# A change to a kernel

A Trainium2 kernel in raw Bass. Each change is traced through the code before it is run; then its result is given, and at the end why.

## The inputs

From the reference program:

~~~python
kernel_name = 'mk_lm_tower_d1_tok_ids512_r4_09cfe0'
~~~

The reference program's inputs, by name, type and shape:

~~~text
x: int32 [16, 256]
L0_tok_W: float32 [128, 50257]
L0_tok_b: float32 [128]
L0_attn_omega: float32 [128]
L0_attn_log_gamma: float32 [128]
L0_attn_dt: float32 []
L0_attn_W_psi: float32 [256, 128]
L0_attn_b_psi: float32 [256]
L0_attn_W_phi: float32 [256, 128]
L0_attn_b_phi: float32 [256]
L0_attn_W_bs: float32 [128, 128]
L0_attn_b_bs: float32 [128]
L0_attn_W_btx: float32 [128, 128]
L0_attn_b_btx: float32 [128]
L0_attn_W_bth: float32 [128, 256]
L0_attn_b_bth: float32 [128]
L0_attn_w_gate: float32 [1, 128]
L0_attn_b_gate: float32 [1]
L0_attn_tau: float32 [1]
L0_attn_beta: float32 [1]
L0_attn_mimo_w: float32 [16, 8, 8]
L0_attn_band_idx: int32 [4, 32]
L0_ffn_Ws: float32 [128, 8]
L0_ffn_bs: float32 [8]
L0_ffn_W1: float32 [8, 128, 512]
L0_ffn_b1: float32 [8, 512]
L0_ffn_W2: float32 [8, 512, 128]
L0_ffn_b2: float32 [8, 128]
~~~

## The kernel

This version passes the check below. Parts that the changes do not touch are left out, as marked.

~~~python
from contextlib import ExitStack
import numpy as np
import concourse.bass as bass
from concourse import mybir
ALU = mybir.AluOpType
ACT = mybir.ActivationFunctionType
AX = mybir.AxisListType
F32 = mybir.dt.float32
I32 = mybir.dt.int32
BF16 = mybir.dt.bfloat16
P = 128
BATCH, SEQ, D = 16, 256, 128
T = BATCH * SEQ
TILES = T // P
GT = 4
GN = GT * P
GB = GN // SEQ
G = T // GN
BANDS = 4
BW = D // BANDS
E = 8
# ... lines 22 to 24 left out
DUMMY = E * REGION
SLOTS = TILES + E
RC = D + 4
# ... lines 28 to 43 left out
def lm_tower(nc, ids, emb, emb_b, wcat, vecs, band, gate_ws, gate_bs, w1, b1, w2, b2, out):
    sorted_rows = nc.dram_tensor("sorted_rows", [DUMMY + P, RC], F32, kind="Internal").ap()
    out_rows = out.rearrange("b l d -> (b l) d")
    with ExitStack() as ctx:
        def sb(name, shape, dt=F32):
            return ctx.enter_context(nc.sbuf_tensor(name, shape, dt))
        def sem(name):
            return ctx.enter_context(nc.semaphore(name))
        bank = [ctx.enter_context(nc.psum_tensor(f"bank{i}", [P, 512], F32)) for i in range(8)]
        idx = sb("idx", [P, TILES], I32)
        embb = sb("embb", [P, D])
        W = sb("W", [P, NW, P])
# ... lines 56 to 63 stand in the diff
        w2s = sb("w2s", [P, E, FC * D])
        b1s = sb("b1s", [P, E, F])
        b2s = sb("b2s", [P, E, D])
        kv = sb("kv", [P, 9])
        ident = sb("ident", [P, P])
        upper = sb("upper", [P, P])
        ones = sb("ones", [P, P])
        upper16 = sb("upper16", [P, P], BF16)
        ones16 = sb("ones16", [P, P], BF16)
        iota_p = sb("iota_p", [P, 1])
        iota_t = sb("iota_t", [P, SEQ])
        tab = sb("tab", [P, 3, SEQ])
        decay = sb("decay", [P, 2 * GB, SEQ])
        selz = sb("selz", [P, 3, 3 * BANDS])
        selw = sb("selw", [P, 2 * NROW - NSUM_W])
        sel5 = selw[:, NROW - NSUM_W:NROW]
        selT = sb("selT", [3 * BANDS, 2, P])
# ... lines 81 to 87 stand in the diff
        padrow = sb("padrow", [P, RC])
        rows_buf = sb("rows_buf", [P, SLOTS * RC])
        feat = rows_buf[:, 0:TILES * D].rearrange("p (a b) -> p a b", b=D)
        xr = rows_buf[:, :].rearrange("p (a b) -> p a b", b=RC)
        bnz = sb("bnz", [P, 2, GT, 6])
        mvz = sb("mvz", [P, 2, GT, 2])
        zs = sb("zs", [P, 4, 2, GT])
        zout = sb("zout", [P, 2, 3, GT])
        xn = sb("xn", [P, GT, D])
# ... lines 97 to 103 left out
        ga = sb("ga", [P, GN])
        wg = sb("wg", [P, GN])
        u = sb("u", [P, 2, GN])
        g_s = sb("g_s", [P, 2, GN])
        spun = sb("spun", [P, 4, GN])
        hpad = sb("hpad", [P, 2 * GB, SEQ + 2])
        fir = sb("fir", [P, 2, GN])
# ... lines 111 to 116 stand in the diff
        bt_ = sb("bnd_t", [P, 20, GT, 2, BANDS])
        t12 = sb("t12", [P, GT, 3 * BANDS])
        t12T = turned[0:3 * BANDS, :]
# ... lines 120 to 126 stand in the diff
        x2 = sb("x2", [P, GT, D])
        x2T = sb("x2T", [P, GN])
        lg = sb("lg", [P, GT, E])
        lt = sb("lt", [P, 4, GT, E])
        ex = sb("ex", [P, GT, E])
        oh = sb("oh", [P, GT, E], BF16)
        lm = sb("lm", [P, 4, GT])
        pos = sb("pos", [P, 3, GT, E])
        posi = sb("posi", [P, 2, GT], I32)
        base = sb("base", [P, 2, E])
        mp = sb("mp", [P, 8, E])
        mcmp = fir[:, 0, 0:E * TILES].rearrange("p (a b) -> p a b", b=TILES)
        mcmp2 = fir[:, 1, 0:SLOTS * E].rearrange("p (a b) -> p a b", b=E)
        mt = sb("mt", [P, 7, SLOTS])
        iota_s = sb("iota_s", [P, SLOTS])
        plan = sb("plan", [P, 2 * SLOTS + E], I32)
        hb, hg, hT = rot[:, 0:2, :], rot[:, 2:4, :], u[:, :, :]
        y2, y2T, yb, yo = (g_s[:, r, c:c + 2 * P].rearrange("p (a b) -> p a b", b=P)
                           for r in range(2) for c in (0, 2 * P))
        tick = sb("tick", [P, 1])
        yid = sb("yid", [P, 2, 1], I32)
        names = (
            "idx_in embb_in vecs_in setup_in weights_in gathered0 gathered1 "
            "pads_made iotas_made consts_made angles_made lgam_exp decay_log tables_made sel_made sel_turned setup_made "
            "z_stats z_var z_seed z_factors xn_made h_made xn_turned xT_made "
            "psi_proj psi_read gate_proj gate_exp gate_made bs_proj bs_read sp1_made w1_made spun_made "
# ... lines 153 to 159 stand in the diff
            "pool_steps act_steps dve_steps f_act_steps").split()
        S = {n: sem(n) for n in names}
        class Steps:
            def __init__(self, eng, name):
                self.eng, self.sem, self.n = eng, S[name], 0
            def go(self, ins):
                self.n += 1
                ins.then_inc(self.sem, 1)
            def wait(self):
                self.eng.wait_ge(self.sem, self.n)
            def __call__(self, ins):
                self.go(ins)
                self.wait()
        def wait(eng, name, n):
            if n > 0:
                eng.wait_ge(S[name], min(n, G))
        def bc(ap, axis, shape):
            return ap.unsqueeze(axis).broadcast_to(shape)
# ... lines 178 to 184 left out
        def at(buf, i):
            if isinstance(i, int):
                return buf[:, i, :]
            return buf[:, bass.ds(i, 1), :].rearrange("p a b -> p (a b)")
        def expert(eng, t):
            return eng.value_load(plan[0:1, t:t + 1] if isinstance(t, int) else plan[0:1, bass.ds(t, 1)],
                                  min_val=0, max_val=E - 1)
# ... lines 192 to 209 left out
        def _(sp):
            sp.dma_start(idx[:, :], ids).then_inc(S["idx_in"], 16)
            sp.dma_start(embb[:, :], emb_b).then_inc(S["embb_in"], 16)
            sp.dma_start(vec[:, :], vecs).then_inc(S["vecs_in"], 16)
            sp.dma_start(bandi[:, :], band).then_inc(S["vecs_in"], 16)
            sp.dma_start(W[:, :, :], wcat).then_inc(S["setup_in"], 16)
            sp.dma_start(gws[:, :], gate_ws).then_inc(S["setup_in"], 16)
            sp.dma_start(gbs[:, :], gate_bs).then_inc(S["setup_in"], 16)
            for g, (to, src) in enumerate(((w1s, w1), (w2s, w2), (b1s, b1), (b2s, b2))):
                sp.wait_ge(S["H_made"], g + 1)
                sp.dma_start(to[:, :, :], src).then_inc(S["weights_in"], 16)
            sp.wait_ge(S["pads_made"], 1)
            sp.dma_start(sorted_rows[DUMMY:DUMMY + P, :], padrow[:, :]).then_inc(S["padded"], 16)
            sp.wait_ge(S["pads_planned"], 1)
            for e in range(E):
                r = sp.value_load(plan[0:1, 2 * SLOTS + e:2 * SLOTS + e + 1], min_val=0, max_val=DUMMY - P)
# ... lines 226 to 233 stand in the diff
            for k in range(DEPTH):
                load(k, k)
            with sp.Fori(DEPTH, SLOTS - DEPTH + 1, DEPTH) as t:
                for k in range(DEPTH):
                    sp.wait_ge(S[f"rows_in{k}"], (16 // DEPTH) * t)
                    sp.sem_inc(S["rows_ready"], 1)
                    load(t + k, k)
            for k in range(DEPTH):
                sp.wait_ge(S[f"rows_in{k}"], 16 * (SLOTS // DEPTH))
                sp.sem_inc(S["rows_ready"], 1)
            for k in range(2):
                sp.wait_ge(S[f"put{k}"], 16 * SLOTS // 2)
        @block.gpsimd
        def _(pool):
# ... lines 248 to 250 left out
            def gather(g):
                for t in range(g * GT, (g + 1) * GT):
                    pool.indirect_dma_start(
                        out=feat[:, t, :], out_offset=None, in_=emb,
                        in_offset=bass.IndirectOffsetOnAxis(ap=idx[:, t:t + 1], axis=0),
# ... lines 256 to 260 left out
            step(pool.iota(iota_p[:, :], pattern=[[0, 1]], base=0, channel_multiplier=1, **kw))
# ... lines 262 to 266 left out
            step(pool.affine_select(out=ident[:, :], in_=ident[:, :], compare_op=ALU.not_equal, fill=1.0,
                                    base=0, pattern=[[-1, P]], channel_multiplier=1))
            pool.iota(iota_t[:, :], pattern=[[1, SEQ]], base=0, channel_multiplier=0, **kw)\
# ... lines 270 to 274 left out
            def z_squares(g):
                pool.wait_ge(S["z_stats"], g + 1)
                step(tt(za[:, 0, :], mean(g), mean(g), ALU.mult))
                step(tt(za[:, 0, :], za[:, 0, :], var(g), ALU.add))
                step(ts(zv[:, 0, :], za[:, 0, :], float(D), NORM_EPS2, ALU.mult, ALU.max))
                step(ts(zv[:, 1, :], zv[:, 0, :], LN_EPS, 0.0, ALU.mult, ALU.add))
                tt(zv[:, 1, :], zv[:, 1, :], var(g), ALU.add).then_inc(S["z_var"], 1)
            def z_factors(g):
                p = g % 2
                pool.wait_ge(S["z_seed"], g + 1)
# ... lines 285 to 295 left out
            mB, rB = bc(m, 3, full), bc(r, 3, full)
            def bands_a(g):
# ... lines 298 to 302 left out
                step(ts(m, st[:, :, 0:2, BANDS], 1.0 / D, 0.0, ALU.mult, ALU.add))
                step(ts(v, st[:, :, 2:4, BANDS], 1.0 / D, 0.0, ALU.mult, ALU.add))
# ... lines 305 to 309 left out
                step(tt(Q, q, bc(bq[:, :, :], 1, full), ALU.add))
# ... lines 311 to 347 left out
            def bands_b(g):
# ... lines 349 to 353 left out
                tt(e4[:, 0, :, :], e4[:, 0, :, :], bc(lns[:, 1, :], 2, [P, GT, BANDS]), ALU.subtract)\
# ... lines 355 to 357 left out
                step(tt(fn, al, bc(ck, 2, full), ALU.mult))
# ... lines 359 to 361 left out
                if g >= 1:
                    pool.wait_ge(S["t12_turned"], g)
                step(ts(t12[:, :, 0:BANDS], fn[:, :, 0, :], 1.0, 0.0, ALU.mult, ALU.add))
                step(ts(t12[:, :, BANDS:2 * BANDS], fn[:, :, 1, :], -1.0, 0.0, ALU.mult, ALU.add))
                tt(t12[:, :, 2 * BANDS:], mf[:, :, 1, :], mf[:, :, 0, :], ALU.subtract).then_inc(S["t12_made"], 1)
            def scatter(g):
                p = g % 2
                pool.wait_ge(S["pos_made"], g + 1)
# ... lines 370 to 377 stand in the diff
            z_squares(0)
            next_gather(2)
            step(pool.memset(decay[:, :, :], 1.0))
            pool.memset(decay[:, :, 0:1], 0.0).then_inc(S["consts_made"], 1)
            z_factors(0)
            z_squares(1)
            step(pool.memset(hpad[:, :, :], 0.0))
            z_factors(1)
            step(pool.memset(upper[:, :], 1.0))
            step(pool.affine_select(out=upper[:, :], in_=upper[:, :], compare_op=ALU.is_gt, fill=0.0,
                                    base=0, pattern=[[1, P]], channel_multiplier=-1))
            step(pool.tensor_copy(upper16[:, :], upper[:, :]))
            step(pool.tensor_copy(ones16[:, :], ones[:, :]))
            step(pool.iota(iota_s[:, :], pattern=[[1, SLOTS]], base=0, channel_multiplier=0, **kw))
            step(pool.iota(tokid[:, :], pattern=[[P, TILES]], base=0, channel_multiplier=1, **kw))
            step(pool.iota(expb[:, :], pattern=[[REGION, E]], base=0, channel_multiplier=0, **kw))
            step(pool.iota(eights[:, :], pattern=[[-1, E]], base=E, channel_multiplier=0, **kw))
            step(pool.memset(base[:, 0, :], 0.0))
            step(pool.memset(padrow[:, :], 0.0))
            pool.memset(padrow[:, D + 3:D + 4], float(T)).then_inc(S["pads_made"], 1)
            z_squares(2)
            z_factors(2)
            next_gather(3)
# ... lines 401 to 414 stand in the diff
                    pool.wait_ge(S["put_ticks"], t)
                pool.wait_ge(S["y_made"], t + 1)
                tt(tick[:, :], ones[:, 0:1], ones[:, 0:1], ALU.mult).then_inc(S["put_ticks"], 1)
                pool.indirect_dma_start(
                    out=out_rows, out_offset=bass.IndirectOffsetOnAxis(ap=yid[:, k, :], axis=0),
                    in_=yo[:, k, :], in_offset=None, bounds_check=T - 1, oob_is_err=False,
                ).then_inc(S[f"put{k}"], 16)
# ... lines 422 to 427 left out
        def _(act):
            A = act.activation
            step = Steps(act, "act_steps")
            def seed(v, y, asked, done, g, bias=0.0):
                act.wait_ge(S[asked], g + 1)
                step(A(y, v, ACT.Ln, bias=bias))
                A(y, y, ACT.Exp, scale=-0.5).then_inc(S[done], 1)
            def z_seed(g):
                seed(zs[:, 1, :, :], zs[:, 2, :, :], "z_var", "z_seed", g)
            def z_rows(g):
                p = g % 2
                act.wait_ge(S["z_factors"], g + 1)
                wait(act, "xn_turned", g)
                f = tiles(feat, g)
                for j in range(GT):
                    last = A(xn[:, j, :], f[:, j, :], ACT.Identity, bias=zout[:, p, 2, j:j + 1],
                             scale=zout[:, p, 1, j:j + 1])
                    if j < GT - 1:
                        step.go(last)
                last.then_inc(S["xn_made"], 1)
                act.wait_ge(S["xn_made"], g + 1)
                step.wait()
                for j in range(GT):
                    last = A(f[:, j, :], f[:, j, :], ACT.Identity, scale=zout[:, p, 0, j:j + 1])
                    if j < GT - 1:
# ... lines 453 to 459 stand in the diff
                    last = A(x2[:, j, :], row[:, p, j, 0:D], ACT.Identity, bias=row[:, p, j, D + 1:D + 2],
                             scale=row[:, p, j, D:D + 1])
                    if j < GT - 1:
                        step.go(last)
                last.then_inc(S["x2_made"], 1)
            act.wait_ge(S["vecs_in"], 32)
            A(kv[:, K_T:K_T + 1], vec[:, C_LGAM:C_LGAM + 1], ACT.Exp).then_inc(S["lgam_exp"], 1)
            act.wait_ge(S["decay_log"], 1)
            A(kv[:, K_R:K_R + 1], kv[:, K_RL:K_RL + 1], ACT.Exp).then_inc(S["tables_made"], 1)
            act.wait_ge(S["angles_made"], 1)
            A(tab[:, 0:2, :], ang[:, :, :], ACT.Sin).then_inc(S["tables_made"], 1)
            A(tab[:, 2, :], ang[:, 0, :], ACT.Sin).then_inc(S["tables_made"], 1)
            def xT_copy(g):
                act.wait_ge(S["xn_turned"], g + 1)
                wait(act, "stats_sum", g - 3)
                A(xT[:, g % 4, :], bank[6][:, :], ACT.Copy).then_inc(S["xT_made"], 1)
            def gate_exp(g):
# ... lines 477 to 480 left out
                A(ga[:, :], bank[2][:, :], ACT.Exp, bias=kv[:, K_NBG:K_NBG + 1], scale=-1.0)\
                    .then_inc(S["gate_exp"], 1)
            def gate_rest(g):
# ... lines 484 to 487 left out
                step(A(gate[:, p, :], ga[:, :], ACT.Ln, bias=1.0))
                A(gate[:, p, :], gate[:, p, :], ACT.Exp, scale=-1.0).then_inc(S["gate_made"], 1)
            def softplus(g, k, proj, read, used, done, x, bias):
# ... lines 491 to 493 left out
                step.go(A(sp_m[:, k, :], x[:, :], ACT.Relu, bias=bias))
                A(sp_l[:, k, :], x[:, :], ACT.Abs, bias=bias).then_inc(S[read], 1)
                act.wait_ge(S[read], g + 1)
                step(A(sp_l[:, k, :], sp_l[:, k, :], ACT.Exp, scale=-1.0))
                A(sp_l[:, k, :], sp_l[:, k, :], ACT.Ln, bias=1.0).then_inc(S[done], 1)
            def exps4(g):
                act.wait_ge(S["logits4"], g + 1)
                A(e4[:, 1, :, :], e4[:, 0, :, :], ACT.Exp).then_inc(S["exps4"], 1)
                act.wait_ge(S["sum4"], g + 1)
                A(lns[:, 1, :], lns[:, 0, :], ACT.Ln).then_inc(S["lnsum4"], 1)
                act.wait_ge(S["log4"], g + 1)
                A(e4[:, 1, :, :], e4[:, 0, :, :], ACT.Exp).then_inc(S["soft4"], 1)
            act.preload_act_table_set("natural_log_exp_and_others")
            z_seed(0)
            z_rows(0)
            xT_copy(0)
            z_seed(1)
            z_rows(1)
            xT_copy(1)
            z_seed(2)
            for i in range(G + 5):
                if 0 <= i - 2 < G:
                    seed(bt_[:, 1, :, :, 0], bt_[:, 2, :, :, 0], "h_var", "h_seed", i - 2)
                if 0 <= i - 1 < G:
                    softplus(i - 1, 1, "bth_proj", "bth_read", "w2_made", "sp2_made", bank[6], kv[:, K_BT:K_BT + 1])
                if 0 <= i - 2 < G:
# ... lines 520 to 545 stand in the diff
                    A(turned[:, :], bank[7][0:NROW, :], ACT.Copy).then_inc(S["sums_copied"], 1)
                    act.wait_ge(S["stats_turned"], g + 1)
# ... lines 548 to 568 stand in the diff
                if not (isinstance(t, int) and t < 2):
                    act.wait_ge(S["hidden_turned"], t - 1)
                A(hg[:, k, :], hb[:, k, :], ACT.Gelu).then_inc(S["hidden_g"], 1)
            def hT_copy(t, k):
                act.wait_ge(S["hidden_turned"], t + 1)
                if not (isinstance(t, int) and t < 2):
                    act.wait_ge(S["y_sum"], t - 1)
                A(hT[:, k, :], bank[4 + k][:, :], ACT.Copy).then_inc(S["hT_made"], 1)
            pipeline(act, ((0, gelu), (-2, hT_copy)))
        @block.tensor
        def _(pe):
            mm = pe.matmul
# ... lines 581 to 584 left out
            mm(bank[1][0:3 * BANDS, 0:P], selz[:, 2, :], W[:, W_MIMO, :], start=True, stop=True)
            for r in range(2):
                mm(bank[2][:, r * 5:r * 5 + 5], W[:, W_PHIN + r, :], sel5[:, :], start=True, stop=True)
            for r in range(2):
                last = mm(bank[3][:, r * 4:r * 4 + 4], bphib[:, r, :], sel5[:, 0:BANDS], start=True, stop=True)
            last.then_inc(S["sel_turned"], 1)
            def turn(dst, src, done):
                for j in range(GT):
                    last = pe.transpose(dst[:, j * P:(j + 1) * P], src[:, j, :], ident[:, :])
                last.then_inc(S[done], 1)
            def z_turn(g):
# ... lines 596 to 598 left out
                turn(bank[6], xn, "xn_turned")
            def psi_project(g):
                pe.wait_ge(S["xT_made"], g + 1)
                wait(pe, "psi_read", g)
                for r in range(2):
                    last = mm(bank[r][:, :], W[:, W_PSI + r, :], xT[:, g % 4, :], start=True, stop=True)
# ... lines 605 to 608 left out
            psi_project(0)
            for i in range(G + 5):
                if 0 <= i - 1 < G:
                    g = i - 1
                    wait(pe, "xT_made", i + 2)
                    mm(bank[6][:, :], W[:, W_BTX, :], xT[:, g % 4, :], start=True, stop=False)
                    pe.wait_ge(S["spun_made"], g + 1)
                    later = b4(bank[6][:, :])[:, :, 1:SEQ]
# ... lines 617 to 646 stand in the diff
                    wait(pe, "gate_exp", i + 1)
                    wait(pe, "h2_stats", g)
                    for r in range(2):
                        mm(bank[2][:, :], W[:, W_MIMO, :], uu[:, r, :], start=(r == 0), stop=False)
# ... lines 651 to 657 stand in the diff
                    last.then_inc(S["phi_proj"], 1)
                if 0 <= i - 3 < G:
                    pe.wait_ge(S["mixed_copied"], i - 2)
                    for j in range(GT):
                        c = slice(j * P, (j + 1) * P)
                        last = pe.transpose(bank[2][:, c], ga[:, c], ident[:, :])
# ... lines 664 to 675 stand in the diff
                        mm(bank[7][0:NROW, :], selw[:, o:o + NROW], H[:, g % 3, k, :], start=False, stop=False)
                    pe.wait_ge(S["hsq_made"], g + 1)
                    pe.wait_ge(S["prod_made"], g + 1)
                    srcs = [hsq[:, 0, :], hsq[:, 1, :], xp[:, 0, :], xp[:, 1, :], xp[:, 2, :], xp[:, 3, :]]
                    for k, x in enumerate(srcs):
                        o = NROW - NSUM_W * (k + 3)
                        last = mm(bank[7][0:NROW, :], selw[:, o:o + NROW], x, start=False, stop=(k == len(srcs) - 1))
                    last.then_inc(S["stats_sum"], 1)
                    pe.wait_ge(S["sums_copied"], g + 1)
                    for j in range(GT):
# ... lines 686 to 708 stand in the diff
            pe.wait_ge(S["weights_in"], 64)
            pe.wait_ge(S["plan_made"], 1)
            def x_turn(t, k):
                pe.wait_ge(S["y2_made"], t + 1)
                if not (isinstance(t, int) and t < 2):
                    pe.wait_ge(S["y2T_made"], t - 1)
                pe.transpose(bank[k][:, 0:P], y2[:, k, :], ident[:, :]).then_inc(S["y2_turned"], 1)
            def up(t, k):
# ... lines 717 to 720 left out
                mm(bank[2 + k][:, :], y2T[:, k, :], at(w1s, e), start=True, stop=True).then_inc(S["hidden"], 1)
# ... lines 722 to 728 left out
            def down(t, k):
# ... lines 730 to 733 left out
                for c in range(FC):
                    w = w2s[:, bass.ds(e, 1), c * D:(c + 1) * D].rearrange("p a b -> p (a b)")
                    last = mm(bank[6 + k][:, 0:D], hT[:, k, c * P:(c + 1) * P], w, start=(c == 0), stop=(c == FC - 1))
# ... lines 737 to 739 left out
        def _(dve):
            step = Steps(dve, "dve_steps")
            tt, ts, stt, cp = dve.tensor_tensor, dve.tensor_scalar, dve.scalar_tensor_tensor, dve.tensor_copy
            col = lambda c: vec[:, c:c + 1]
            kc = lambda c: kv[:, c:c + 1]
            def z_stats(g):
# ... lines 746 to 748 left out
                step(tt(f, f, bc(embb[:, :], 1, [P, GT, D]), ALU.add))
                if g >= 2:
                    dve.wait_ge(S["z_factors"], g - 1)
                for j in range(GT):
                    step.go(dve.bn_stats(bnz[:, p, j, :], f[:, j, :]))
                step.wait()
                for j in range(GT):
                    last = dve.bn_aggr(mvz[:, p, j, :], bnz[:, p, j, :])
                    if j < GT - 1:
                        step.go(last)
# ... lines 759 to 764 left out
            step.go(tt(kc(K_ADT), kc(K_ADT), col(C_DT), ALU.max))
            step.go(ts(kc(K_NBG), col(C_BGATE), -1.0, None, ALU.mult))
            step.go(tt(kc(K_BT), col(C_BBTX), col(C_BBTH), ALU.add))
            step.go(ts(kc(K_BETA), col(C_BETA), 1.0 / BW, None, ALU.mult))
            step.go(ts(kc(K_TINV), col(C_TAU), 1e-4, None, ALU.max))
            step.wait()
            step(dve.reciprocal(kc(K_TINV), kc(K_TINV)))
            step.go(ts(kc(K_TINV), kc(K_TINV), 1.0 / BW, None, ALU.mult))
# ... lines 773 to 776 left out
            step.go(cp(ang[:, 0, :], ang[:, 1, :]))
            step.go(ts(rnd[:, 0, :], ang[:, 1, :], 1.0 / TWO_PI, 0.25, ALU.mult, ALU.add))
            step.go(ts(rnd[:, 1, :], ang[:, 1, :], 1.0 / TWO_PI, None, ALU.mult))
# ... lines 780 to 786 left out
            step(cp(bandf[:, :], bandi[:, :]))
            step(ts(bandf[:, :], bandf[:, :], iota_p[:, 0:1], None, ALU.is_equal))
            step(dve.tensor_reduce(sel5[:, 0:BANDS], bandf[:, :].rearrange("p (k w) -> p k w", k=BANDS), AX.X, ALU.add))
            for r in range(2):
                step.go(ts(bphib[:, r, :], ones[:, :], col(C_BPHI + r), None, ALU.mult))
            for s in range(3):
                step.go(cp(selz[:, s, s * BANDS:(s + 1) * BANDS], sel5[:, 0:BANDS]))
            step.wait()
            cp(kc(K_T), kc(K_BT)).then_inc(S["sel_made"], 1)
            z_stats(1)
            dve.wait_ge(S["setup_in"], 48)
            step.go(ts(bth_neg[:, :], W[:, W_BTH, :], -1.0, None, ALU.mult))
            dve.wait_ge(S["sel_turned"], 1)
            step.go(cp(selT[:, :, :], bank[0][0:3 * BANDS, 0:2 * P].rearrange("p (a b) -> p a b", a=2)))
            step.go(cp(mimoC[:, :], bank[1][0:3 * BANDS, 0:P]))
            step.go(cp(wq[:, NPROD * NSUM_W:], bank[2][:, 0:10]))
            step.go(cp(bq[:, :, :], bank[3][:, 0:8].rearrange("p (a b) -> p a b", a=2)))
# ... lines 804 to 807 left out
            cp(kc(K_T), kc(K_R)).then_inc(S["setup_made"], 1)
# ... lines 809 to 812 left out
            cs = lambda k: bc(tab[:, k, :], 1, [P, GB, SEQ])
            def cs2(k):
                return bc(tab[:, k:k + 2, :], 2, [P, 2, GB, SEQ])
            def psi_turn(g):
# ... lines 817 to 819 left out
                for k, (r, c) in enumerate(((0, 0), (1, 1), (1, 0), (0, 1))):
                    last = stt(b4(rot[:, k, :]), b4(bank[r][:, :]), col(C_BPSI + r), cs(c), ALU.add, ALU.mult)
                    if k < 3:
                        step.go(last)
# ... lines 824 to 826 left out
                step.go(tt(psi[:, p, 0, :], rot[:, 0, :], rot[:, 1, :], ALU.add))
                step(tt(psi[:, p, 1, :], rot[:, 2, :], rot[:, 3, :], ALU.subtract))
            def scan(g, k, made, w_made, dst):
# ... lines 830 to 836 left out
                step(tt(u[:, :, :], psi[:, p, :, :], bc(wg[:, :], 1, [P, 2, GN]), ALU.mult))
# ... lines 838 to 843 left out
                for q in range(2):
                    last = tt(dst[:, 2 * q:2 * q + 2, :].rearrange("p r (b t) -> p r b t", b=GB), gs, cs2(q), ALU.mult)
                    if q == 0 or k == 1:
                        step.go(last)
# ... lines 848 to 850 left out
            def main_scan(g):
                scan(g, 1, "sp2_made", "w2_made", rot)
                step.wait()
                for r in range(2):
                    step.go(tt(hpad[:, r * GB:(r + 1) * GB, 2:2 + SEQ], b4(rot[:, 2 * r, :]), b4(rot[:, 2 * r + 1, :]),
# ... lines 856 to 864 left out
            def products(g):
# ... lines 866 to 869 left out
                for k, (hr, pr) in enumerate(((0, 0), (1, 1), (0, 1), (1, 0))):
                    last = stt(xp[:, k, :], bank[4 + pr][:, :], col(C_BPHI + pr), H[:, g % 3, hr, :], ALU.add, ALU.mult)
                    if k < 3:
                        step.go(last)
                last.then_inc(S["prod_made"], 1)
            def weigh(g):
                dve.wait_ge(S["spread"], g + 1)
                if g >= 1:
                    dve.wait_ge(S["mixed"], g)
# ... lines 879 to 889 stand in the diff
                    step.go(dve.bn_stats(bnd[:, j, :], h2[:, j, :]))
                step.wait()
                for j in range(GT):
                    last = dve.bn_aggr(mvd[:, j, :], bnd[:, j, :])
                    if j < GT - 1:
                        step.go(last)
# ... lines 896 to 902 stand in the diff
                step(ts(v, mvd[:, :, 1], LN_EPS, None, ALU.add))
                dve.wait_ge(S["h2_seed"], g + 1)
                newton_v(y, v, t)
                step.go(cp(row[:, p, :, D:D + 1], y.unsqueeze(2)))
                stt(row[:, p, :, D + 1:D + 2], mvd[:, :, 0:1], -1.0, y.unsqueeze(2), ALU.mult, ALU.mult)\
                    .then_inc(S["row_made"], 1)
            def route(g):
# ... lines 910 to 916 stand in the diff
                tt(lt[:, 0, :, :], lg[:, :, :], bc(lm[:, 0, :], 2, e3), ALU.subtract).then_inc(S["shifted8"], 1)
                step(tt(pick, lg[:, :, :], bc(lm[:, 0, :], 2, e3), ALU.is_ge))
                step(tt(first, pick, bc(eights[:, :], 1, e3), ALU.mult))
                step(dve.tensor_reduce(lm[:, 1, :], first, AX.X, ALU.max))
                tt(oh[:, :, :], first, bc(lm[:, 1, :], 2, e3), ALU.is_equal).then_inc(S["onehot_made"], 1)
            def place(g):
                p = g % 2
# ... lines 924 to 937 stand in the diff
            z_stats(2)
# ... lines 939 to 948 stand in the diff
                    main_scan(i - 1)
                    products(i - 1)
# ... lines 951 to 957 stand in the diff
                    scout(i)
            n_e = base[:, 0, :]
            begun, ends, starts = (mp[:, k, :] for k in range(3))
            step(tt(mp[:, 5, :], n_e, expb[:, :], ALU.add))
            cp(plan[:, 2 * SLOTS:], mp[:, 5, :]).then_inc(S["pads_planned"], 1)
            full = [P, E, TILES]
            step.go(cp(mcmp[:, :, :], bc(n_e, 2, full)))
            step.go(ts(mp[:, 4, :], expb[:, :], 0.0, 1.0, ALU.mult, ALU.add))
            step.wait()
            step(ts(mt[:, 6, 0:TILES], iota_s[:, 0:TILES], float(P), None, ALU.mult))
            step(tt(mcmp[:, :, :], mcmp[:, :, :], bc(mt[:, 6, 0:TILES], 1, full), ALU.is_gt))
# ... lines 969 to 971 left out
            fs = [P, SLOTS, E]
            step(tt(mcmp2[:, :, :], bc(iota_s[:, :], 2, fs), bc(starts, 1, fs), ALU.is_ge))
            step(dve.tensor_reduce(mt[:, 0, :], mcmp2[:, :, :], AX.X, ALU.add))
            step(ts(mt[:, 0, :], mt[:, 0, :], -1.0, None, ALU.add))
            step(tt(mcmp2[:, :, :], mcmp2[:, :, :], bc(starts, 1, fs), ALU.mult))
# ... lines 977 to 980 left out
            step(ts(mt[:, 4, :], iota_s[:, :], ends[:, E - 1:E], None, ALU.is_ge))
# ... lines 982 to 984 left out
            step.go(cp(plan[:, 0:SLOTS], mt[:, 0, :]))
            cp(plan[:, SLOTS:2 * SLOTS], mt[:, 3, :]).then_inc(S["plan_made"], 1)
# ... lines 987 to 989 left out
            def f_in(t, k):
# ... lines 991 to 993 left out
                ts(y2[:, k, :], at(xr, t)[:, 0:D], at(xr, t)[:, D:D + 1], at(xr, t)[:, D + 1:D + 2], ALU.mult, ALU.add)\
                    .then_inc(S["y2_made"], 1)
            def f_turned(t, k):
# ... lines 997 to 999 left out
                cp(y2T[:, k, :], bank[k][:, 0:P]).then_inc(S["y2T_made"], 1)
# ... lines 1001 to 1006 left out
            def f_out(t, k):
# ... lines 1008 to 1011 left out
                tt(yb[:, k, :], bank[6 + k][:, 0:D], at(b2s, e), ALU.add).then_inc(S["y_steps"], 1)
                cp(yid[:, k, :], at(xr, t)[:, D + 3:D + 4]).then_inc(S["y_steps"], 1)
                dve.wait_ge(S["y_steps"], 2 * t + 2)
                stt(yo[:, k, :], yb[:, k, :], at(xr, t)[:, D + 2:D + 3], at(xr, t)[:, 0:D], ALU.mult, ALU.add)\
                    .then_inc(S["y_made"], 1)
            pipeline(dve, ((2, f_in), (1, f_turned), (0, f_bias), (-3, f_out)))
def kernel(x, L0_tok_W, L0_tok_b, L0_attn_omega, L0_attn_log_gamma, L0_attn_dt, L0_attn_W_psi, L0_attn_b_psi,
# ... lines 1019 to 1028 left out
    mimo_t = np.zeros((D, D), mimo.dtype)
# ... lines 1030 to 1033 left out
    blocks = [w_psi[:D].T, w_psi[D:].T, w_phi[:D].T, w_phi[D:].T, n(L0_attn_W_bs).T, n(L0_attn_W_btx).T,
              w_bth[:, :D].T, w_bth[:, D:].T, np.broadcast_to(n(L0_attn_w_gate).reshape(D, 1), (D, D)),
              mimo_t, w_phi[:D], w_phi[D:]]
    one = lambda v: np.broadcast_to(n(v).reshape(1), (D,))
    b_psi, b_phi = n(L0_attn_b_psi), n(L0_attn_b_phi)
    cols = [b_psi[:D], b_psi[D:], b_phi[:D], b_phi[D:], n(L0_attn_b_bs), n(L0_attn_b_btx), n(L0_attn_b_bth),
            n(L0_attn_omega), n(L0_attn_log_gamma), one(L0_attn_dt), one(L0_attn_b_gate), one(L0_attn_tau),
            one(L0_attn_beta)]
    arrays = {
# ... lines 1043 to 1045 left out
        "wcat": lay(np.stack(blocks, axis=1)),
        "vecs": lay(np.stack(cols, axis=1)),
# ... lines 1048 to 1051 left out
        "b1": every(L0_ffn_b1).reshape(P, E, F),
        "w2": lay(n(L0_ffn_W2).reshape(E, FC, P, D).transpose(2, 0, 1, 3)).reshape(P, E, FC * D),
        "b2": every(L0_ffn_b2).reshape(P, E, D),
# ... lines 1055 to 1058 left out
    out = nc.dram_tensor("out", (BATCH, SEQ, D), F32, kind="ExternalOutput").ap()
# ... lines 1060 to 1062 left out
~~~

## The check

Each version is built for the chip and then run in the instruction-level simulator with its race detector on. The run must end, and the outputs must be finite and agree with the reference within bounds. A version can fail by a data race, a semaphore race, a deadlock, NaN or inf, wrong values, a read of memory that it has not written, or a refusal by the build. The simulator fills memory that was never written with NaN and refuses most reads of bytes that still belong to an earlier tile. The race detector takes semaphore waits and drains, with what follows from them, as order. Queue order serves between TensorE's matmuls and transposes, except in the row-tile case below; on another engine it does not order a compute instruction's write after an earlier compute instruction's read, whatever the distance. It also counts as data races, when nothing orders them, two engines on one PSUM bank and 32-partition quadrant, reads included; two matmuls from different row tiles of one tiling mode into one bank and quadrant; and two Pool instructions in which different Q7 cores both read or both write the same 16 partitions, the cores being counted from each operand's start partition. A wait on an engine's compute instruction covers its earlier compute instructions. Most reads of SBUF or PSUM bytes last written under another tensor's name are refused, padding included.

## Change 1, to the kernel above

~~~diff
--- before.py
+++ after.py
@@ -56,8 +56,6 @@
         bth_neg = sb("bth_neg", [P, P])
         eps1 = sb("eps1", [P, 1])
         vec = sb("vec", [P, NC])
-        bandi = sb("bandi", [P, P], I32)
-        bandf = sb("bandf", [P, P])
         gws = sb("gws", [P, E])
         gbs = sb("gbs", [P, E])
         w1s = sb("w1s", [P, E, F])
@@ -81,7 +79,6 @@
         mimoC = sb("mimoC", [3 * BANDS, P])
         wq = sb("wq", [P, NROW])
         bq = sb("bq", [P, 2, BANDS])
-        bphib = sb("bphib", [P, 2, P])
         tokid = sb("tokid", [P, TILES])
         expb = sb("expb", [P, E])
         eights = sb("eights", [P, E])
@@ -111,6 +108,8 @@
         rnd = fir[:, :, 0:SEQ]
         H = sb("H", [P, 3, 2, GN])
         hsq = sb("hsq", [P, 2, GN])
+        bandi, bandf = hsq[:, 0, 0:P].bitcast(I32), hsq[:, 0, P:2 * P]
+        bphib = hsq[:, 1, 0:2 * P].rearrange("p (a b) -> p a b", a=2)
         xp = sb("xp", [P, 4, GN])
         st = sb("st", [P, GT, NPROD + 2, NSUM_W])
         turned = sb("turned", [NROW, GN])
@@ -120,7 +119,7 @@
         e4 = sb("e4", [P, 2, GT, BANDS])
         lns = sb("lns", [P, 2, GT])
         uu = sb("uu", [P, 2, GN])
-        row = sb("row", [P, 2, GT, RC])
+        row = sb("row", [P, 3, GT, RC])
         bnd = sb("bnd", [P, GT, 6])
         mvd = sb("mvd", [P, GT, 2])
         ds_ = sb("ds_", [P, 4, GT])
@@ -153,7 +152,7 @@
             "bth_proj bth_read sp2_made w2_made H_made hsq_made phi_proj prod_made "
             "stats_sum sums_copied stats_turned stats_copied h_var h_seed a_var a_seed logits4 exps4 sum4 lnsum4 log4 soft4 t12_made t12_turned t12_copied spread uu_made mixed mixed_copied mixed_turned "
             "h2_stats h2_seed row_made x2_made x2_turned x2T_made router_logits logits_read shifted8 exps8 onehot_made "
-            "ranks_made pos_made scattered0 scattered1 "
+            "ranks_made pos_made scattered0 scattered1 scattered2 "
             "pads_planned plan_made padded rows_in0 rows_in1 rows_in2 rows_in3 "
             "y2_made y2_turned y2T_made hidden hidden_b hidden_g hidden_turned hT_made y_sum y_made "
             "put0 put1 put_ticks y_steps rows_ready "
@@ -226,8 +225,8 @@
                 sp.dma_start(sorted_rows[bass.ds(r, P), :], padrow[:, :]).then_inc(S["padded"], 16)
             sp.wait_ge(S["plan_made"], 1)
             sp.wait_ge(S["padded"], 16 * (E + 1))
-            for k in range(2):
-                sp.wait_ge(S[f"scattered{k}"], 16 * GT * (G // 2))
+            for k in range(3):
+                sp.wait_ge(S[f"scattered{k}"], 16 * GT * len(range(k, G, 3)))
             def load(t, k):
                 r = sp.value_load(plan[0:1, bass.ds(SLOTS + t, 1)], min_val=0, max_val=DUMMY)
                 sp.dma_start(at(xr, t), sorted_rows[bass.ds(r, P), :]).then_inc(S[f"rows_in{k}"], 16)
@@ -370,8 +369,8 @@
                 for j in range(GT):
                     pool.indirect_dma_start(
                         out=sorted_rows, out_offset=bass.IndirectOffsetOnAxis(ap=posi[:, p, j:j + 1], axis=0),
-                        in_=row[:, p, j, :], in_offset=None,
-                    ).then_inc(S[f"scattered{p}"], 16)
+                        in_=row[:, g % 3, j, :], in_offset=None,
+                    ).then_inc(S[f"scattered{g % 3}"], 16)
             def next_gather(g):
                 pool.wait_ge(S[f"gathered{g % 2}"], 16 * GT * (g // 2))
                 gather(g)
@@ -401,14 +400,15 @@
             for i in range(G + 5):
                 if 0 <= i - 2 < G:
                     bands_a(i - 2)
+                if i + 3 < G:
+                    z_squares(i + 3)
                 if 0 <= i - 2 < G:
                     bands_b(i - 2)
-                if 0 <= i - 4 < G:
-                    scatter(i - 4)
+                if 0 <= i - 5 < G:
+                    scatter(i - 5)
                 if i + 4 < G:
                     next_gather(i + 4)
                 if i + 3 < G:
-                    z_squares(i + 3)
                     z_factors(i + 3)
             def put(t, k):
                 if not (isinstance(t, int) and t == 0):
@@ -453,7 +453,7 @@
                         step.go(last)
                 last.then_inc(S["h_made"], 1)
             def x2_rows(g):
-                p = g % 2
+                p = g % 3
                 act.wait_ge(S["row_made"], g + 1)
                 wait(act, "x2_turned", g)
                 for j in range(GT):
@@ -520,26 +520,32 @@
                     seed(bt_[:, 16, :, 0, :], bt_[:, 14, :, 0, :], "a_var", "a_seed", i - 2)
                 if 0 <= i < G:
                     gate_exp(i)
-                if 0 <= i - 4 < G:
-                    act.wait_ge(S["shifted8"], i - 3)
-                    A(ex[:, :, :], lt[:, 0, :, :], ACT.Exp).then_inc(S["exps8"], 1)
-                if 0 <= i < G:
                     gate_rest(i)
                     softplus(i, 0, "bs_proj", "bs_read", "w1_made", "sp1_made", bank[3], vec[:, C_BBS:C_BBS + 1])
                 if 0 <= i - 3 < G:
                     act.wait_ge(S["mixed"], i - 2)
                     A(ga[:, :], bank[2][:, :], ACT.Copy).then_inc(S["mixed_copied"], 1)
-                if i + 2 < G:
-                    z_rows(i + 2)
+                if i + 3 < G:
+                    z_seed(i + 3)
                 if 0 <= i - 2 < G:
                     exps4(i - 2)
+                if 0 <= i - 4 < G:
+                    g = i - 4
+                    act.wait_ge(S["x2_turned"], g + 1)
+                    wait(act, "router_logits", g)
+                    A(x2T[:, :], bank[3][:, :], ACT.Copy).then_inc(S["x2T_made"], 1)
                 if 0 <= i - 1 < G:
                     g = i - 1
                     act.wait_ge(S["H_made"], g + 1)
                     wait(act, "stats_sum", g)
                     A(hsq[:, :, :], H[:, g % 3, :, :], ACT.Square).then_inc(S["hsq_made"], 1)
+                if i + 2 < G:
+                    z_rows(i + 2)
                 if 0 <= i - 3 < G:
                     seed(mvd[:, :, 1], ds_[:, 1, :], "h2_stats", "h2_seed", i - 3, bias=eps1[:, :])
+                if 0 <= i - 4 < G:
+                    act.wait_ge(S["shifted8"], i - 3)
+                    A(ex[:, :, :], lt[:, 0, :, :], ACT.Exp).then_inc(S["exps8"], 1)
                 if 0 <= i - 1 < G:
                     g = i - 1
                     act.wait_ge(S["stats_sum"], g + 1)
@@ -548,21 +554,13 @@
                     wait(act, "logits4", g)
                     A(st[:, :, :, :].rearrange("p a b c -> p (a b c)"), bank[7][:, 0:GT * NROW], ACT.Copy)\
                         .then_inc(S["stats_copied"], 1)
+                if i + 2 < G:
+                    xT_copy(i + 2)
                 if 0 <= i - 3 < G:
                     x2_rows(i - 3)
-                if i + 2 < G:
-                    xT_copy(i + 2)
-                if i + 3 < G:
-                    z_seed(i + 3)
-                if 0 <= i - 3 < G:
-                    g = i - 3
-                    act.wait_ge(S["x2_turned"], g + 1)
-                    wait(act, "router_logits", g)
-                    A(x2T[:, :], bank[3][:, :], ACT.Copy).then_inc(S["x2T_made"], 1)
                 if 0 <= i - 2 < G:
                     act.wait_ge(S["t12_turned"], i - 1)
                     wait(act, "mixed", i - 2)
-                    wait(act, "stats_turned", i)
                     A(t12T[:, :], bank[7][0:3 * BANDS, :], ACT.Copy).then_inc(S["t12_copied"], 1)
             def gelu(t, k):
                 act.wait_ge(S["hidden_b"], t + 1)
@@ -617,30 +615,12 @@
                     for k, w in enumerate((W[:, W_BTH, :], bth_neg[:, :], W[:, W_BTH + 1, :], W[:, W_BTH + 1, :])):
                         last = mm(later, w, b4(spun[:, k, :])[:, :, 0:SEQ - 1], start=False, stop=(k == 3))
                     last.then_inc(S["bth_proj"], 1)
-                if 0 <= i - 4 < G:
-                    g = i - 4
-                    pe.wait_ge(S["x2T_made"], g + 1)
-                    wait(pe, "t12_copied", i - 2)
-                    wait(pe, "pos_made", g)
-                    for j in range(GT):
-                        last = mm(bank[7][:, j * E:(j + 1) * E], x2T[:, j * P:(j + 1) * P], gws[:, :],
-                                  start=True, stop=True)
-                    last.then_inc(S["router_logits"], 1)
                 if 0 <= i < G:
                     x = xT[:, i % 4, :]
                     wait(pe, "h2_stats", i - 3)
                     mm(bank[2][:, :], W[:, W_GATE, :], x, start=True, stop=True).then_inc(S["gate_proj"], 1)
-                    wait(pe, "x2T_made", i - 3)
+                    wait(pe, "pos_made", i - 4)
                     mm(bank[3][:, :], W[:, W_BS, :], x, start=True, stop=True).then_inc(S["bs_proj"], 1)
-                if 0 <= i - 4 < G:
-                    pe.wait_ge(S["onehot_made"], i - 3)
-                    for j in range(GT + 1):
-                        o = bank[7][:, j * E:(j + 1) * E]
-                        for s in range(j):
-                            last = mm(o, ones16[:, :], oh[:, s, :], start=(s == 0), stop=(s == j - 1 and j == GT))
-                        if j < GT:
-                            last = mm(o, upper16[:, :], oh[:, j, :], start=(j == 0), stop=True)
-                    last.then_inc(S["ranks_made"], 1)
                 if 0 <= i - 3 < G:
                     g = i - 3
                     pe.wait_ge(S["uu_made"], g + 1)
@@ -651,7 +631,6 @@
                     mm(bank[2][:, :], mimoC[:, :], t12T[:, :], start=False, stop=True).then_inc(S["mixed"], 1)
                 if 0 <= i - 1 < G:
                     g = i - 1
-                    wait(pe, "prod_made", g)
                     wait(pe, "uu_made", i - 2)
                     for r in range(2):
                         last = mm(bank[4 + r][:, :], W[:, W_PHI + r, :], xT[:, g % 4, :], start=True, stop=True)
@@ -664,12 +643,22 @@
                     last.then_inc(S["mixed_turned"], 1)
                 if i + 1 < G:
                     psi_project(i + 1)
+                if 0 <= i - 4 < G:
+                    g = i - 4
+                    pe.wait_ge(S["x2_made"], g + 1)
+                    wait(pe, "bs_read", i + 1)
+                    wait(pe, "pos_made", g)
+                    turn(bank[3], x2, "x2_turned")
+                    pe.wait_ge(S["x2T_made"], g + 1)
+                    for j in range(GT):
+                        last = mm(bank[3][:, j * E:(j + 1) * E], x2T[:, j * P:(j + 1) * P], gws[:, :],
+                                  start=True, stop=True)
+                    last.then_inc(S["router_logits"], 1)
                 if 0 <= i - 1 < G:
                     g = i - 1
                     pe.wait_ge(S["H_made"], g + 1)
                     wait(pe, "stats_copied", g)
                     wait(pe, "t12_copied", i - 2)
-                    wait(pe, "pos_made", i - 3)
                     mm(bank[7][0:NROW, :], wq[:, :], xT[:, g % 4, :], start=True, stop=False)
                     for k in range(2):
                         o = NROW - NSUM_W * (k + 1)
@@ -686,23 +675,25 @@
                         last = pe.transpose(bank[7][:, j * NROW:(j + 1) * NROW], turned[:, j * P:(j + 1) * P],
                                             ident[0:NROW, 0:NROW])
                     last.then_inc(S["stats_turned"], 1)
-                if 0 <= i - 3 < G:
-                    pe.wait_ge(S["x2_made"], i - 2)
-                    wait(pe, "bs_read", i + 1)
-                    wait(pe, "x2T_made", i - 3)
-                    turn(bank[3], x2, "x2_turned")
+                if 0 <= i - 4 < G:
+                    pe.wait_ge(S["onehot_made"], i - 3)
+                    for j in range(GT + 1):
+                        o = bank[3][:, j * E:(j + 1) * E]
+                        for s in range(j):
+                            last = mm(o, ones16[:, :], oh[:, s, :], start=(s == 0), stop=(s == j - 1 and j == GT))
+                        if j < GT:
+                            last = mm(o, upper16[:, :], oh[:, j, :], start=(j == 0), stop=True)
+                    last.then_inc(S["ranks_made"], 1)
                 if i + 2 < G:
                     z_turn(i + 2)
                 if 0 <= i - 2 < G:
                     pe.wait_ge(S["t12_made"], i - 1)
                     wait(pe, "stats_copied", i)
-                    wait(pe, "pos_made", i - 3)
                     for j in range(GT):
                         last = pe.transpose(bank[7][0:3 * BANDS, j * P:(j + 1) * P], t12[:, j, :], ident[:, :])
                     last.then_inc(S["t12_turned"], 1)
                     pe.wait_ge(S["t12_copied"], i - 1)
                     wait(pe, "prod_made", i)
-                    wait(pe, "uu_made", i - 2)
                     for r in range(2):
                         last = mm(bank[4 + r][:, :], selT[:, r, :], t12T[:, :], start=True, stop=True)
                     last.then_inc(S["spread"], 1)
@@ -879,11 +870,11 @@
                 step.go(tt(uu[:, 0, :], H[:, g % 3, 0, :], bank[4][:, :], ALU.mult))
                 tt(uu[:, 1, :], H[:, g % 3, 1, :], bank[5][:, :], ALU.mult).then_inc(S["uu_made"], 1)
             def residual(g):
-                p = g % 2
+                p = g % 3
                 dve.wait_ge(S["mixed_turned"], g + 1)
                 dve.wait_ge(S["h_made"], g + 1)
-                if g >= 2:
-                    dve.wait_ge(S[f"scattered{p}"], 16 * GT * (g // 2))
+                if g >= 3:
+                    dve.wait_ge(S[f"scattered{p}"], 16 * GT * (g // 3))
                 h2 = row[:, p, :, 0:D]
                 step(tt(h2, tiles(feat, g), bank[2][:, :].rearrange("p (a b) -> p a b", a=GT), ALU.add))
                 for j in range(GT):
@@ -896,7 +887,7 @@
                     else:
                         last.then_inc(S["h2_stats"], 1)
             def residual_factors(g):
-                p = g % 2
+                p = g % 3
                 v, y, t = (ds_[:, k, :] for k in range(3))
                 dve.wait_ge(S["h2_stats"], g + 1)
                 step.go(cp(row[:, p, :, D + 3:D + 4], tiles(tokid, g).unsqueeze(2)))
@@ -910,7 +901,7 @@
                 dve.wait_ge(S["router_logits"], g + 1)
                 e3 = [P, GT, E]
                 first, pick, best = lt[:, 1, :, :], lt[:, 2, :, :], lt[:, 3, :, :]
-                tt(lg[:, :, :], bank[7][:, 0:GT * E].rearrange("p (a b) -> p a b", a=GT),
+                tt(lg[:, :, :], bank[3][:, 0:GT * E].rearrange("p (a b) -> p a b", a=GT),
                    bc(gbs[:, :], 1, e3), ALU.add).then_inc(S["logits_read"], 1)
                 dve.wait_ge(S["logits_read"], g + 1)
                 step(dve.tensor_reduce(lm[:, 0, :], lg[:, :, :], AX.X, ALU.max))
@@ -924,14 +915,14 @@
                 e3 = [P, GT, E]
                 dve.wait_ge(S["exps8"], g + 1)
                 step(dve.tensor_reduce(lm[:, 2, :], ex[:, :, :], AX.X, ALU.add))
-                step(dve.reciprocal(row[:, p, :, D + 2:D + 3], lm[:, 2, :].unsqueeze(2)))
+                step(dve.reciprocal(row[:, g % 3, :, D + 2:D + 3], lm[:, 2, :].unsqueeze(2)))
                 a, b = pos[:, 0, :, :], pos[:, 1, :, :]
                 step(tt(base[:, 1, :], base[:, 0, :], expb[:, :], ALU.add))
                 dve.wait_ge(S["ranks_made"], g + 1)
                 dve.wait_ge(S["onehot_made"], g + 1)
-                step.go(tt(a, bank[7][:, 0:GT * E].rearrange("p (a b) -> p a b", a=GT), bc(base[:, 1, :], 1, e3), ALU.add))
+                step.go(tt(a, bank[3][:, 0:GT * E].rearrange("p (a b) -> p a b", a=GT), bc(base[:, 1, :], 1, e3), ALU.add))
                 step.wait()
-                step.go(tt(base[:, 0, :], base[:, 0, :], bank[7][:, GT * E:(GT + 1) * E], ALU.add))
+                step.go(tt(base[:, 0, :], base[:, 0, :], bank[3][:, GT * E:(GT + 1) * E], ALU.add))
                 step(tt(b, a, oh[:, :, :], ALU.mult))
                 step(dve.tensor_reduce(lm[:, 3, :], b, AX.X, ALU.add))
                 cp(posi[:, p, :], lm[:, 3, :]).then_inc(S["pos_made"], 1)
@@ -939,10 +930,10 @@
             for i in range(G + 5):
                 if 0 <= i < G:
                     psi_turn(i)
+                if 0 <= i - 5 < G:
+                    place(i - 5)
                 if 0 <= i - 3 < G:
                     weigh(i - 3)
-                if 0 <= i - 4 < G:
-                    route(i - 4)
                 if i + 3 < G:
                     z_stats(i + 3)
                 if 0 <= i - 1 < G:
@@ -951,7 +942,7 @@
                 if 0 <= i - 3 < G:
                     residual(i - 3)
                 if 0 <= i - 4 < G:
-                    place(i - 4)
+                    route(i - 4)
                 if 0 <= i - 3 < G:
                     residual_factors(i - 3)
                 if 0 <= i < G:
~~~

### Trace

1. The hunks, in order.
   - `bandi`, `bandf` and `bphib` become views of `hsq`.
   - `row` grows from 2 to 3 slots, and `scattered2` is added. SP's wait for the scatters runs over three counters.
   - `scatter` reads `row[:, g % 3]` and increments `scattered{g % 3}`. It keeps `posi[:, p]` with `p = g % 2`.
   - Pool: `z_squares(i+3)` moves before `bands_b`, and `scatter` moves to i-5.
   - ACT: `z_seed`, `z_rows`, the x2T copy, exps8 and `xT_copy` are reordered, and the `stats_turned` wait before the t12T copy goes.
   - PE: router logits and ranks move from bank 7 to bank 3, and x2 is turned at i-4. Waits on `pos_made`, `prod_made` and `uu_made` change.
   - DVE: `residual` uses slot g % 3 and its counter. `place` moves to i-5, `route` follows `residual`, and both read bank 3.

2. Sizes. T = 4096 and GN = 512, so G = 8 and i runs 0..12. `place(i-5)` and `scatter(i-5)` reach g = 7 at i = 12. SBUF changes by -512-512-1024+2112 = +64 bytes per partition. The total cannot be formed from the printed lines.

3. Aliases in `hsq`. Are the setup values overwritten early? The first ACT Square into `hsq` waits `H_made` >= 1. That depends on the tables and projections, after the DVE setup that waits `sel_turned`, by which PE has read `bphib`. The DMA writes `bandi` under `hsq`'s own tensor, and int32 and fp32 both have 4-byte elements. The reuse is ordered.

4. Bank 3 on PE.
   - Does `bs_proj(i)` overwrite an unread projection? For i = 1..4, step `wait(pe, "xT_made", i + 2)` covers `xT_copy(i+1)`, which ACT issues after `softplus(i-1, 0)`. From i = 5 on, the previous trip's `wait(pe, "bs_read", i + 1)` covers it.
   - `pos_made` >= i-4 covers the rank reads of `place(i-5)`.
   - The x2 turn waits `bs_read` and `pos_made`. Logits overwrite it only after `x2T_made`. Ranks wait `onehot_made`, which follows `logits_read`.
   No pair on bank 3 stays open.

5. Removed PE and ACT waits.
   - `prod_made` before phi(i-1): trip i-1 already executed `pe.wait_ge(S["prod_made"], g + 1)` in the statistics block, with g = i-2.
   - `uu_made` i-2 before spread: the phi block waits it in the same trip. At i = 9 that block is absent, but the mimo block waits `uu_made` 7 = i-2.
   - `pos_made` on bank 7: the router has left that bank.
   - `stats_turned` i before the t12T copy: the `stats_turned` g+1 wait stands earlier in the trip; at i = 9 the value 8 was met at i = 8.
   All of these close.

6. Cycles, in a middle trip i = 6.
   - DVE runs `psi_turn(6)`, `place(1)` (ranks and exps8 from trip 5), `weigh(3)`, `z_stats(9)` absent, main scan, products, residual(3), route(2).
   - PE's `bs_proj` needs `place(1)`, which is early on DVE. PE's x2 turn needs `x2_rows(2)` from trip 5, then the x2T copy, which ACT issues before hsq.
   - ACT waits `shifted8` only after `h2_seed(3)`, and DVE's route(2) needs neither `h2_seed(3)` nor anything later on ACT.
   - At i = 0, Pool `z_squares(3)` needs `z_stats(3)`, while ACT `z_seed(3)` precedes `exps4`, matching Pool's new order.
   The printed lines show no cycle.

7. Small router buffers. `ex` is rewritten by ACT after `shifted8` of group i-4, which DVE issues after `place(i-5)` has read `ex` under completed steps. `oh` is rewritten by route(i-4) after `place(i-5)` waited `ranks_made`. `row[g % 3]` is rewritten by `residual(g)` after `scattered{p}` >= 64*(g//3). For g = 7 that is `scattered1` >= 128, meaning scatters 1 and 4, so row slot 1 is safe.

8. `posi` still has two slots. Which wait holds `cp(posi[:, p, :], lm[:, 3, :])` of `place(g)` behind the indirect DMAs of `scatter(g-2)`, which take their offsets from `posi[:, p, j:j + 1]`? `place` itself waits only `exps8`, `ranks_made`, `onehot_made` and DVE's own `dve_steps`. The old `residual(g)` waited for scatter g-2 by the parity counter; the new one waits for scatter g-3.

9. The count by hand.
   - g = 2: `place(2)` runs at i = 7. `residual(3)` at i = 6 waited `scattered0` >= 64, which is scatter 0. Closed.
   - g = 4: `residual(5)` at i = 8 waited `scattered2` >= 64, which is scatter 2. Closed.
   - g = 6: `residual(7)` at i = 10 waited scatter 4, and `place(6)` runs at i = 11. Closed.
   - g = 7: `place(7)` runs at i = 12 and needs scatter 5. That would take `residual(8)`, but `0 <= i - 3 < G` stops at 7. DVE's last scatter wait is for scatter 4.

10. Could another chain order scatter 5 before `place(7)`? Pool issues scatter 5 at i = 10, after its last `bands_b(7)` at i = 9. In trips 10, 11 and 12 Pool only scatters, so no Pool increment other than `scattered2` follows scatter 5 inside the loop. `place(7)` depends on `ranks_made` 8 and `exps8` 8, whose chain runs through residual(7), x2_rows(7), the PE turn and route(7), none of which waits on those DMAs. SP waits `scattered2` only after `plan_made`, far later. The Trainium skill's DMA page gives the completion semaphore as the ordering available to an author, and here nobody on that path waits it. Thus DVE writes `posi[:, 1, :]` unordered with scatter 5's offset reads.

11. Weighing. The DVE write of `posi` slot 1 in `place(7)` against the Pool-issued DMA reads of scatter 5 has no ordering path on any schedule, so a detector working from waits should report it. Wrong row positions would be only a timing-dependent consequence. No deadlock or earlier bank fault was found. The forecast is a data race on `posi` in the pipeline's last trip.

Verdict before the run: it fails with a data race (chance of passing: 7 in 100).

### Result

The version failed with a data race.

~~~text
RaceCondition: Single-core race (core 0)
WRITE(posi) without proper synchronization with prior op READ(posi) that updates scattered2 to 80, but this WRITE only waited on scattered2 >= 64.
Prior Instruction I-1702 :  PL DMACopy out=[dt.float32@sorted_rows_set:[[132, 33920], [1, 132]]] in=[dt.float32@row_set+1056:[[1584, 128], [1, 132]], dt.int32@posi_set+4:[[8, 128], [1, 1]], R[Pool_last_index_1700]] queue=qPoolDynamic mode=Copy oob_is_err=True cce_op=AluOpType.bypass single_packet=False ant_dge_precooked=False  update:S[scattered2]+=16
Current Instruction I-4981 : DVE TensorCopy wait:S[dve_steps]>=465 out=[dt.int32@posi_set+4:[[8, 128], [1, 4]]] in=[dt.float32@lm_set+12:[[16, 128], [1, 4]]]  update:S[pos_made]++1
~~~

## Trying a fix

Steps 8 to 10 already found this fault. The current `DVE TensorCopy` is the `cp` of `place(7)` into `posi` slot 1; the prior `DMACopy`, raising `scattered2` to 80, is the first DMA of scatter 5, while DVE had only waited `scattered2` >= 64. The repair tried here makes `place(g)` wait for scatter g-2.

~~~diff
--- before.py
+++ after.py
@@ -926,4 +926,6 @@
                 step(tt(b, a, oh[:, :, :], ALU.mult))
                 step(dve.tensor_reduce(lm[:, 3, :], b, AX.X, ALU.add))
+                if g >= 2:
+                    dve.wait_ge(S[f"scattered{(g - 2) % 3}"], 16 * GT * ((g - 2) // 3 + 1))
                 cp(posi[:, p, :], lm[:, 3, :]).then_inc(S["pos_made"], 1)
             z_stats(2)
~~~

For g = 7 the new wait is `scattered2` >= 128, the full count of scatters 2 and 5, so the offset reads have ended before the write. The next increments of each counter come from scatter g+1, which needs a later `pos_made`, so no semaphore race arises. Scatter g-2 is issued two trips before `place(g)` and needs only `place(g-2)`, so no cycle forms. What remains is a hidden second fault in the last trip or the expert phase. Chance of passing: 88 in 100.

The patched version passed the check.

The run confirms that no race on `posi` remains under the simulator; the patched version was not run on a chip. The wait cures the fault. For g = 2 to 6 it repeats what `residual(g + 1)` already gave; for g = 7 it holds back only the last `cp` of `place(7)`, and what DVE issues after it, until scatter 5 has completed. It could also stand at the head of `place`. The forecast's "needs only `place(g-2)`" is false: in the same trip, for g = 2 to 6, Pool also runs `bands_a(g + 1)` and `bands_b(g + 1)` first; for g = 7 it has run those of group 7 in the trip before.

## Why change 1 failed

By the Trainium skill's DMA page, a DMA's accesses are ordered before a later write by waiting for its completion semaphore. Before the change, the parity wait in `residual(7)` was `scattered1` >= 192, scatters 1, 3 and 5, and it stood before `place(7)`.

On a chip, an overtaken offset read would send group 5's rows to group 7's positions. Whether `place(7)` can arrive that early was not run.

The trace in hindsight. Steps 8 to 10 decided it: the `posi` reuse at distance 2, the count by hand up to `place(7)`, and the missing `residual(8)`. One clause of step 10, "no Pool increment other than `scattered2` follows scatter 5 inside the loop", needs correcting: `scatter(6)` increments `scattered0` and `scatter(7)` increments `scattered1`. DVE waits for neither increment: its last scatter wait in the failing version, in `residual(7)`, is met by scatters 1 and 4, so the conclusion stands. Steps 2 and 3 lean partly on left-out lines, for the space total and for the start of the scan chain. The patched version supports steps 4 to 7 under the simulator only.

To carry over. When a buffer's slot count and its completion wait move to a longer distance, list every other buffer that the same wait protected, and count the last trips, where the later iteration that happened to wait no longer exists.
